# A change to a kernel

A Trainium2 kernel in Tile for eight cores. Each change is traced through the code before it is run; then its result is given, and at the end why.

## The inputs

From the reference program:

~~~python
kernel_name = 'mk_flamingo_gated_d1_seqx_r2_3557a7'
~~~

The reference program's inputs, by name, type and shape, before any split over the cores:

~~~text
x: bfloat16 [16, 512, 512]
ctx_1024: bfloat16 [16, 512, 512]
g_xattn: bfloat16 [1]
g_ffn: bfloat16 [1]
L0_xattn_Wq: bfloat16 [512, 1024]
L0_xattn_Wk: bfloat16 [512, 1024]
L0_xattn_Wv: bfloat16 [512, 1024]
L0_xattn_Wo: bfloat16 [1024, 512]
L0_ffn_W_r: bfloat16 [512, 512]
L0_ffn_W_k: bfloat16 [512, 512]
L0_ffn_W_v: bfloat16 [512, 512]
L0_ffn_mu_r: bfloat16 [512]
L0_ffn_mu_k: bfloat16 [512]
~~~

## The kernel

This version passes the check below.

~~~python
from concourse import mybir
import concourse.bass as bass
from concourse.libnrt import PhysicalAddress, get_dma_mask_from_physical, logical_to_physical_core_id
F32 = mybir.dt.float32
BF = mybir.dt.bfloat16
I32 = mybir.dt.int32
AF = mybir.ActivationFunctionType
ALU = mybir.AluOpType
B = 2
S = 512
D = 512
H = 16
NP = 8
VW = 66
EPS = 1e-5
CLAMP = 60.0
def input_shard_spec():
    ax = ("core_a", "core_b", "hbm")
    return {"x": (ax, None, None), "ctx_1024": (ax, None, None)}
def kernel(tc, ins, outs):
    nc = tc.nc
    out = outs[0]
    x_d, c_d = ins["x"], ins["ctx_1024"]
    groups = [list(range(8))]
    with (
        tc.sbuf_pool(name="const", bufs=1) as cst,
        tc.sbuf_pool(name="work", bufs=2) as wk,
        tc.sbuf_pool(name="recv", bufs=1) as rp,
        tc.psum_pool(name="ps_s", bufs=2) as ps_s,
        tc.psum_pool(name="ps_m", bufs=2) as ps_m,
        tc.psum_pool(name="ps_o", bufs=1) as ps_o,
        tc.psum_pool(name="ps_t", bufs=1) as ps_t,
    ):
        x_sb = [cst.tile([128, 4, D], BF, name=f"x{b}") for b in range(B)]
        c_sb = [wk.tile([128, 4, D], BF, name="raw", bufs=3) for b in range(B)]
        wq = cst.tile([128, 4, 1024], BF, name="wq")
        wk_ = cst.tile([128, 4, 1024], BF, name="wk_")
        wv = cst.tile([128, 4, 1024], BF, name="wv")
        wo = cst.tile([128, 8, D], BF, name="wo")
        wfrT = cst.tile([128, 4, 4, 128], BF, name="wfrT")
        wfkT = cst.tile([128, 4, 4, 128], BF, name="wfkT")
        wfvT = cst.tile([128, 4, 4, 128], BF, name="wfvT")
        def load_act(dst, src, b, lo=0, hi=4):
            nc.sync.dma_start(out=dst[:, lo:hi, :],
                              in_=src[b].rearrange("(t p) d -> p t d", p=128)[:, lo:hi, :])
        def load_w(dst, name, lo=None, hi=None):
            src = ins[name].rearrange("(c p) n -> p c n", p=128)
            if lo is None:
                nc.sync.dma_start(out=dst[:], in_=src)
            else:
                nc.sync.dma_start(out=dst[:, :, lo:hi], in_=src[:, :, lo:hi])
        load_act(c_sb[0], c_d, 0, 0, 2)
        load_act(c_sb[0], c_d, 0, 2, 4)
        load_w(wk_, "L0_xattn_Wk", 0, 256)
        load_act(x_sb[0], x_d, 0)
        load_w(wk_, "L0_xattn_Wk", 256, 512)
        load_w(wq, "L0_xattn_Wq", 0, 512)
        load_w(wv, "L0_xattn_Wv", 0, 512)
        load_w(wk_, "L0_xattn_Wk", 512, 1024)
        load_w(wq, "L0_xattn_Wq", 512, 1024)
        load_w(wv, "L0_xattn_Wv", 512, 1024)
        mu = cst.tile([128, 2, 4], BF, name="mu")
        g_raw = cst.tile([128, 2], BF, name="g_raw")
        wfk = wk.tile([128, 4, D], BF, name="raw", bufs=3)
        load_w(wfk, "L0_ffn_W_k")
        load_act(c_sb[1], c_d, 1)
        load_act(x_sb[1], x_d, 1)
        load_w(wo, "L0_xattn_Wo")
        nc.sync.dma_start(out=mu[:, 0, :], in_=ins["L0_ffn_mu_r"].rearrange("(c p) -> p c", p=128))
        nc.sync.dma_start(out=mu[:, 1, :], in_=ins["L0_ffn_mu_k"].rearrange("(c p) -> p c", p=128))
        nc.sync.dma_start(out=g_raw[:, 0:1], in_=ins["g_xattn"][:].partition_broadcast(128))
        nc.sync.dma_start(out=g_raw[:, 1:2], in_=ins["g_ffn"][:].partition_broadcast(128))
        wfr = wk.tile([128, 4, D], BF, name="raw", bufs=3)
        load_w(wfr, "L0_ffn_W_r")
        wfv = wk.tile([128, 4, D], BF, name="raw", bufs=3)
        load_w(wfv, "L0_ffn_W_v")
        ident = cst.tile([128, 128], BF, name="ident")
        nc.gpsimd.memset(ident[:], 1.0)
        nc.gpsimd.affine_select(ident[:], ident[:], [[-1, 128]], ALU.is_equal, 0.0,
                                base=0, channel_multiplier=1)
        vaug = [cst.tile([128, 4, H, VW], BF, name=f"vaug{b}") for b in range(B)]
        nc.gpsimd.memset(vaug[0][:, :, :, 64:66], 1.0)
        band = cst.tile([128, 2, 384], BF, name="band")
        nc.gpsimd.memset(band[:], 8.0 * CLAMP)
        for lo, sgn in ((0, -1), (256, 1)):
            blk = band[:, :, lo:lo + 128]
            nc.gpsimd.affine_select(blk, blk, [[0, 2], [sgn, 128]], ALU.is_ge, -16384.0,
                                    base=0, channel_multiplier=-sgn)
        nc.gpsimd.memset(vaug[1][:, :, :, 64:66], 1.0)
        every = [rp.tile([128, 7, D], BF, name=f"every{i}") for i in range(4)]
        for e in every:
            nc.gpsimd.memset(e[:].rearrange("p r d -> p (r d)").bitcast(F32), 0.0)
        mub = cst.tile([128, 2, 4, 128], BF, name="mub")
        gt = cst.tile([128, 2], F32, name="gt")
        rcs = cst.tile([128, 32, 4], F32, name="rcs")
        def small_consts():
            nc.gpsimd.tensor_copy(mub[:], mu[:].unsqueeze(3).to_broadcast([128, 2, 4, 128]))
            nc.scalar.activation(gt[:], g_raw[:], AF.Tanh)
            nc.vector.tensor_scalar(gt[:, 1:2], gt[:, 1:2], 0.5, None, ALU.mult)
        def rstd_ops(var, n, res):
            h = wk.tile([128, n], F32, name=f"nv{n}", bufs=3)
            y = wk.tile([128, n], F32, name=f"ny{n}", bufs=4)
            q = wk.tile([128, n], F32, name=f"nq{n}", bufs=3)
            res.append(y)
            yield nc.vector.tensor_scalar(h[:], var, 0.5, 0.5 * EPS, ALU.mult, ALU.add)
            yield nc.vector.tensor_scalar(y[:].bitcast(I32), h[:].bitcast(I32), -0.5, float(0x5F3759DF - 0x400000),
                                          ALU.mult, ALU.add)
            for _ in range(2):
                if n == 1:
                    yield nc.vector.scalar_tensor_tensor(q[:], y[:], y[:], h[:], ALU.mult, ALU.mult)
                else:
                    yield nc.vector.tensor_tensor(q[:], y[:], y[:], ALU.mult)
                    yield nc.vector.tensor_tensor(q[:], q[:], h[:], ALU.mult)
                yield nc.vector.scalar_tensor_tensor(y[:], q[:], 1.5, y[:], ALU.subtract, ALU.mult)
        def transpose_block(dst, src, on_act=False):
            pt = ps_t.tile([128, 512], BF, name="pt")
            for c in range(4):
                nc.tensor.transpose(pt[:, c * 128:(c + 1) * 128], src[:, c * 128:(c + 1) * 128], ident[:])
            res = pt[:, 0:512].rearrange("p (c t) -> p c t", c=4)
            if on_act:
                nc.scalar.activation(dst, res, AF.Copy)
            else:
                nc.vector.tensor_copy(dst, res)
        def stats(mv, src):
            st = wk.tile([128, 6], F32, name="st")
            nc.vector.bn_stats(st[:], src)
            nc.vector.bn_aggr(mv, st[:])
        cT = [None] * B
        xnT = [None] * B
        def flip_many(dst, srcs, pt, act, scale=None):
            for k, src in enumerate(srcs):
                for c in range(4):
                    o = k * 512 + c * 128
                    nc.tensor.transpose(pt[:, o:o + 128], src[:, c * 128:(c + 1) * 128], ident[:])
            n = len(srcs)
            res = pt.rearrange("p (t c q) -> p t c q", t=n, c=4)
            if act:
                nc.scalar.activation(dst[:, 0:act], res[:, 0:act], AF.Copy, scale=1.0 if scale is None else scale)
            if act < n:
                nc.vector.tensor_copy(dst[:, act:n], res[:, act:n])
        def flip_pair(dst, srcs, act, scale=None):
            pt = ps_m.tile([128, 512], F32, name="pm")[:].bitcast(BF)
            flip_many(dst, srcs, pt, act, scale)
        def prep_c(b, t):
            if cT[b] is None:
                cT[b] = wk.tile([128, 4, 4, 128], BF, name="cT")
            flip_pair(cT[b][:, t:t + 2], [c_sb[b][:, t + k, :] for k in range(2)], 2)
        mv4 = {}
        def prep_x_ops(b, t, g=2):
            mv = wk.tile([128, g, 2], F32, name=f"mv{g}", bufs=2)
            sts = []
            for k in range(g):
                st = wk.tile([128, 6], F32, name="st", bufs=4)
                yield nc.vector.bn_stats(st[:], x_sb[b][:, t + k, :])
                sts.append(st)
            for k in range(g):
                yield nc.vector.bn_aggr(mv[:, k, :], sts[k][:])
            res = []
            for k in range(0, g, 2):
                mvs[b, t + k] = (mv[:, k:k + 2, :], res, k)
            yield from rstd_ops(mv[:, :, 1], g, res)
        mvs = {}
        def norm_x_ops(b, t):
            mv, (rs,), o = mvs[b, t]
            xn = wk.tile([128, 2, D], BF, name="xn2")
            mvs[b, t] = xn
            for k in range(2):
                yield nc.vector.tensor_scalar(xn[:, k, :], x_sb[b][:, t + k, :], mv[:, k, 0:1], rs[:, o + k:o + k + 1],
                                              ALU.subtract, ALU.mult)
        def prep_x(b, t, act=1):
            if xnT[b] is None:
                xnT[b] = wk.tile([128, 4, 4, 128], BF, name="xnT")
            xn = mvs.pop((b, t))
            flip_pair(xnT[b][:, t:t + 2], [xn[:, k, :] for k in range(2)], act)
        def transpose_weight(raw, dst, t, scale=None):
            flip_pair(dst[:, t:t + 2], [raw[:, t + k, :] for k in range(2)], 2, scale)
        def proj_v(b, t, n):
            pm = ps_m.tile([128, 512], F32, name="pm")
            for c in range(4):
                nc.tensor.matmul(pm[:], lhsT=cT[b][:, t, c, :],
                                 rhs=wv[:, c, n * 512:(n + 1) * 512], start=c == 0, stop=c == 3)
            nc.scalar.activation(vaug[b][:, t, n * 8:(n + 1) * 8, 0:64],
                                 pm[:].rearrange("p (h d) -> p h d", h=8), AF.Copy)
        kT, qT = {}, {}
        def proj(dst, nm, w, src, b, p):
            pm = ps_m.tile([128, 512], F32, name="pm")
            for c in range(4):
                nc.tensor.matmul(pm[:].rearrange("p (t q) -> p t q", t=4), lhsT=w[:, c, p * 128:(p + 1) * 128],
                                 rhs=src[b][:, :, c, :],
                                 start=c == 0, stop=c == 3)
            t = wk.tile([128, S], BF, name=nm, bufs=12)
            nc.scalar.activation(t[:], pm[:], AF.Copy)
            dst[b, p] = t
        def proj_k(b, p):
            proj(kT, "kT", wk_, cT, b, p)
        def proj_q(b, p):
            proj(qT, "qT", wq, xnT, b, p)
        def kblocks(i):
            return [j for j in (i - 1, i, i + 1) if 0 <= j < 4]
        def scores(b, i, p):
            js = kblocks(i)
            w = 128 * len(js)
            k, q = kT[b, p], qT[b, p]
            sp = ps_s.tile([128, 2, 512], F32, name="sp")
            for n, j in enumerate(js):
                for h in range(2):
                    nc.tensor.matmul(sp[:, h, n * 128:(n + 1) * 128],
                                     lhsT=k[64 * h:64 * h + 64, j * 128:(j + 1) * 128],
                                     rhs=q[64 * h:64 * h + 64, i * 128:(i + 1) * 128], start=True, stop=True)
            return sp
        def clamp(b, i, p, sp):
            w = 128 * len(kblocks(i))
            sc = wk.tile([128, 2, 384], F32, name="sc", bufs=3)
            off = 128 if i == 0 else 0
            nc.vector.scalar_tensor_tensor(sc[:, :, 0:w], sp[:, :, 0:w], -8.0 * CLAMP,
                                           band[:, :, off:off + w], ALU.max, ALU.min)
            return sc
        def expo(b, i, p, sc):
            w = 128 * len(kblocks(i))
            PT = wk.tile([128, 2, 384], BF, name="PT", bufs=4)
            nc.scalar.activation(PT[:, :, 0:w], sc[:, :, 0:w], AF.Exp, scale=0.125)
            return PT
        ons, pos, ots = {}, {}, {}
        def attend(b, i, p, PT):
            js = kblocks(i)
            r = b * 4 + i
            if p == 0:
                ons[r] = wk.tile([128, 1024], BF, name="on", bufs=2)
            if p % 2 == 0:
                pos[r] = ps_o.tile([128, 4, 65], F32, name="po")
            po = pos[r]
            for h in range(2):
                for n, j in enumerate(js):
                    nc.tensor.matmul(po[:, 2 * (p % 2) + h, :], lhsT=PT[:, h, n * 128:(n + 1) * 128],
                                     rhs=vaug[b][:, j, 2 * p + h, 0:65],
                                     start=n == 0, stop=n == len(js) - 1)
        def recip(b, i, p):
            r = b * 4 + i
            nc.vector.reciprocal(rcs[:, r * 4 + p // 2, :].unsqueeze(2), pos[r][:, :, 64:65])
        def scale(b, i, p):
            r = b * 4 + i
            g = p // 2
            rc = rcs[:, r * 4 + g, :].unsqueeze(2)
            nc.vector.tensor_tensor(ons[r][:, g * 256:(g + 1) * 256].rearrange("p (h d) -> p h d", h=4),
                                    pos[r][:, :, 0:64], rc.to_broadcast([128, 4, 64]), ALU.mult)
        def flip_on(r, half):
            if half == 0:
                ots[r] = wk.tile([128, 8, 128], BF, name="ot", bufs=2)
            transpose_block(ots[r][:, 4 * half:4 * half + 4, :], ons[r][:, 512 * half:512 * half + 512], on_act=True)
        x1s = {}
        x2T = {}
        mixed, kss, sgs = {}, {}, {}
        def out_proj(b, t, part=(0, 8)):
            r = b * 4 + t
            if part[0] == 0:
                pms[r] = ps_m.tile([128, 512], F32, name="pm")
            for p in range(*part):
                nc.tensor.matmul(pms[r][:], lhsT=ots[r][:, p, :], rhs=wo[:, p, :],
                                 start=p == 0, stop=p == NP - 1)
        pms, xns = {}, {}
        def norm2_ops(b, t):
            r = b * 4 + t
            x1 = wk.tile([128, D], F32, name="x1", bufs=3)
            x1s[r] = x1
            yield nc.vector.scalar_tensor_tensor(x1[:], pms.pop(r)[:], gt[:, 0:1], x_sb[b][:, t, :], ALU.mult, ALU.add)
            st = wk.tile([128, 6], F32, name="st", bufs=4)
            yield nc.vector.bn_stats(st[:], x1[:])
            mv = wk.tile([128, 2], F32, name="mv1", bufs=4)
            yield nc.vector.bn_aggr(mv[:], st[:])
            res = []
            yield from rstd_ops(mv[:, 1:2], 1, res)
            xn = wk.tile([128, D], BF, name="xn", bufs=2)
            xns[r] = xn
            yield nc.vector.tensor_scalar(xn[:], x1[:], mv[:, 0:1], res[0][:], ALU.subtract, ALU.mult)
        def turn(b, t):
            r = b * 4 + t
            x2 = wk.tile([128, 4, 130], BF, name="x2T", bufs=2)
            if t == 0:
                nc.gpsimd.memset(x2[:, :, 0:2], 0.0)
            else:
                nc.vector.tensor_copy(x2[:, :, 0:2], x2T[r - 1][:, :, 128:130])
            transpose_block(x2[:, :, 2:130], xns.pop(r)[:], on_act=True)
            x2T[r] = x2
        def mix_ops(b, t):
            r = b * 4 + t
            cur = x2T[r][:, :, 2:130]
            prv = x2T[r][:, :, 1:129]
            df = wk.tile([128, 4, 128], BF, name="df", bufs=2)
            yield nc.vector.tensor_tensor(df[:], cur, prv, ALU.subtract)
            xr = wk.tile([128, 4, 128], BF, name="xr", bufs=2)
            xk = wk.tile([128, 4, 128], BF, name="xk", bufs=2)
            if r >= 6:
                yield nc.vector.tensor_tensor(xk[:], df[:], mub[:, 1], ALU.mult)
                yield nc.vector.tensor_tensor(xk[:], xk[:], prv, ALU.add)
            else:
                nc.gpsimd.tensor_tensor(xk[:], df[:], mub[:, 1], ALU.mult)
                nc.gpsimd.tensor_tensor(xk[:], xk[:], prv, ALU.add)
            nc.gpsimd.tensor_tensor(xr[:], df[:], mub[:, 0], ALU.mult)
            nc.gpsimd.tensor_tensor(xr[:], xr[:], prv, ALU.add)
            mixed[r] = (xr, xk)
        def ffn_k(b, t):
            xr, xk = mixed[b * 4 + t]
            pk = ps_m.tile([128, 512], F32, name="pm")
            for n in range(4):
                for c in range(4):
                    nc.tensor.matmul(pk[:, n * 128:(n + 1) * 128], lhsT=wfkT[:, n, c, :],
                                     rhs=xk[:, c, :], start=c == 0, stop=c == 3)
            ks = wk.tile([128, 512], BF, name="ks")
            ka = wk.tile([128, 512], F32, name="ka", bufs=1)
            if b * 4 + t == 7:
                nc.scalar.activation(ka[:, 0:256], pk[:, 0:256], AF.Relu)
                nc.vector.tensor_scalar(ka[:, 256:512], pk[:, 256:512], 0.0, None, ALU.max)
                nc.scalar.activation(ks[:, 0:256], ka[:, 0:256], AF.Square)
                nc.vector.tensor_tensor(ks[:, 256:512], ka[:, 256:512], ka[:, 256:512], ALU.mult)
            else:
                nc.scalar.activation(ka[:], pk[:], AF.Relu)
                nc.scalar.activation(ks[:], ka[:], AF.Square)
            kss[b * 4 + t] = ks
        def ffn_r(b, t):
            xr, xk = mixed[b * 4 + t]
            pr = ps_m.tile([128, 512], F32, name="pm")
            for c in range(4):
                nc.tensor.matmul(pr[:].rearrange("p (t q) -> p t q", t=4), lhsT=xr[:, c, :], rhs=wfrT[:, :, c, :],
                                 start=c == 0, stop=c == 3)
            sg = wk.tile([128, D], F32, name="sg")
            nc.scalar.activation(sg[:], pr[:], AF.Tanh, scale=0.5)
            sgs[b * 4 + t] = sg
        def ffn_v(b, t):
            ks = kss.pop(b * 4 + t)
            pv = ps_m.tile([128, 512], F32, name="pm")
            for c in range(4):
                nc.tensor.matmul(pv[:].rearrange("p (t q) -> p t q", t=4), lhsT=ks[:, c * 128:(c + 1) * 128],
                                 rhs=wfvT[:, :, c, :], start=c == 0, stop=c == 3)
            pms[b * 4 + t] = pv
        def finish_ops(b, t):
            sg, pv = sgs.pop(b * 4 + t), pms.pop(b * 4 + t)
            yield nc.vector.scalar_tensor_tensor(sg[:], sg[:], 1.0, pv[:], ALU.add, ALU.mult)
            y = wk.tile([128, D], BF, name="y")
            ys[b * 4 + t] = y
            (nc.vector if b * 4 + t == 7 else nc.gpsimd).tensor_tensor(y[:], sg[:], x1s[b * 4 + t][:], ALU.add)
        ys = {}
        outv = out.rearrange("(r b) s d -> b s r d", r=8)
        def gather(cc, b, t, y):
            rows = slice(t * 128, (t + 1) * 128)
            nc.sync.dma_start(out=outv[b, rows, 0, :], in_=y[:])
            for arm in tc.SwitchCoreId([mybir.EngineType.Pool], n=256):
                first = arm.logical - arm.logical % 8
                phys = [logical_to_physical_core_id(first + r, arm.node_id_4, trn_type="TRN2") for r in range(8)]
                masks = [get_dma_mask_from_physical(p, phys[0]) for p in phys]
                r = arm.logical % 8
                if r:
                    to = PhysicalAddress.from_phys(phys[0])
                    cc.remote_dma(every[t][:, r - 1, :], y[:], remote_sem=cc.sems[t], pid=to.pnc,
                                  routing_id=to.rid, dma_engine_mask=masks[r])
                else:
                    if t == 0:
                        cc.wait_entry_barrier(synchronizes=[e[:] for e in every])
                    inc = sum(bin(m).count("1") for m in masks[1:])
                    cc.wait_inc(cc.sems[t], inc, acquire=[every[t][:]])
            nc.sync.dma_start(out=outv[b, rows, 1:8, :], in_=every[t][:])
        def gathers():
            for b in range(B):
                yield
                with tc.collective(replica_groups=groups, shared_outs=[e[:] for e in every], sems=4,
                                   stream=f"post{b}") as cc:
                    for t in range(4):
                        if t:
                            yield
                        gather(cc, b, t, ys.pop(b * 4 + t))
            yield
        gath = gathers()
        next(gath)
        NU = 64
        units = [(r // 4, r % 4, p) for r in range(8) for p in range(NP)]
        Z, M, ends = {}, {}, set()
        def put(where, n, *fs):
            where.setdefault(n, []).extend(fs)
        def micro(n, gen, plan):
            for k, count in enumerate(plan):
                put(M, n + k, *[lambda: next(gen, None)] * count)
        def warm(k):
            pt = ps_t.tile([128, 512], BF, name="pt")
            for _ in range(k):
                nc.tensor.transpose(pt[:, 0:128], ident[:], ident[:])
        L = lambda f, *a: (lambda: f(*a))
        K, Q, V = (lambda b, p: L(proj_k, b, p)), (lambda b, p: L(proj_q, b, p)), (lambda b, t, h: L(proj_v, b, t, h))
        W = lambda raw, dst, t: L(transpose_weight, raw, dst, t, gt[:, 1:2] if raw is wfv else None)
        plan = {
            0: (Q(0, 2), Q(0, 3), K(0, 4), Q(0, 4)),
            1: (K(0, 5), Q(0, 5), V(0, 0, 1)),
            2: (K(0, 6), Q(0, 6), K(0, 7), Q(0, 7)),
            3: (V(0, 1, 1), V(0, 2, 0), L(prep_c, 1, 0), L(prep_c, 1, 2)),
            4: (V(0, 2, 1), L(prep_x, 1, 0), L(prep_x, 1, 2), W(wfk, wfkT, 0), small_consts),
            5: (W(wfk, wfkT, 2), K(1, 0), Q(1, 0)),
            6: (V(0, 3, 0), W(wfr, wfrT, 0)),
            7: (V(0, 3, 1), W(wfr, wfrT, 2), K(1, 1)),
            8: (W(wfv, wfvT, 0), W(wfv, wfvT, 2), Q(1, 1), K(1, 2), Q(1, 2)),
            9: (K(1, 3), Q(1, 3)),
            12: (K(1, 4), Q(1, 4)),
            13: (K(1, 5), Q(1, 5), V(1, 0, 0)),
            14: (V(1, 1, 0),),
            15: (K(1, 6),),
            16: (Q(1, 6), K(1, 7)),
            17: (Q(1, 7), V(1, 0, 1)),
            18: (V(1, 1, 1),),
            19: (V(1, 2, 0),),
            20: (V(1, 2, 1),),
            23: (V(1, 3, 0),),
            24: (V(1, 3, 1),),
        }
        for d, work in plan.items():
            put(Z, d, *work)
        micro(1, prep_x_ops(1, 0), (12,))
        micro(2, norm_x_ops(1, 0), (2,))
        micro(2, prep_x_ops(1, 2), (12,))
        micro(3, norm_x_ops(1, 2), (2,))
        for r in range(8):
            b, t = r // 4, r % 4
            n = 4 * r
            Z.setdefault(n + 3, []).insert(1, L(flip_on, r, 0))
            if r < 7:
                put(Z, n + 5, L(flip_on, r, 1))
                put(Z, n + 6, L(out_proj, b, t))
                micro(n + 7, norm2_ops(b, t), (5, 5))
                if r < 6:
                    Z.setdefault(n + 9, []).insert(0, L(turn, b, t))
                    micro(n + 10, mix_ops(b, t), (4,))
                    Z.setdefault(n + 11, []).extend([L(ffn_k, b, t), L(ffn_r, b, t)])
                    put(Z, n + 12, L(ffn_v, b, t))
                    micro(n + 13, finish_ops(b, t), (2,))
                    ends.add(n + 13)
                else:
                    put(Z, 32, L(turn, b, t))
                    micro(33, mix_ops(b, t), (4,))
                    put(Z, 33, L(ffn_k, b, t), L(ffn_r, b, t), L(ffn_v, b, t))
                    micro(34, finish_ops(b, t), (2,))
                    ends.add(34)
            else:
                put(Z, 32, L(out_proj, b, t, (0, 4)), L(flip_on, r, 1), L(out_proj, b, t, (4, 8)))
                micro(33, norm2_ops(b, t), (11,))
                put(Z, 33, L(turn, b, t), L(warm, 20))
                micro(34, mix_ops(b, t), (4,))
                put(Z, 34, L(ffn_k, b, t), L(ffn_r, b, t), L(ffn_v, b, t))
                micro(35, finish_ops(b, t), (2,))
                ends.add(35)
        E = mybir.EngineType
        with tc.manual_schedule(engines={E.PE, E.Activation, E.DVE, E.Pool}):
            warm(24)
            cT[0] = wk.tile([128, 4, 4, 128], BF, name="cT")
            for t in (0, 2):
                pt = ps_s.tile([128, 2, 512], F32, name="sp")[:, 0, :].bitcast(BF)
                flip_many(cT[0][:, t:t + 2], [c_sb[0][:, t + k, :] for k in range(2)], pt, 2 - t)
            for _ in prep_x_ops(0, 0, 4):
                pass
            for t in (0, 2):
                for _ in norm_x_ops(0, t):
                    pass
            for p in range(4):
                proj_k(0, p)
            proj_v(0, 0, 0)
            proj_v(0, 1, 0)
            prep_x(0, 0, 2)
            prep_x(0, 2, 0)
            proj_q(0, 0)
            proj_q(0, 1)
            PTs = {}
            for d in range(max(ends) + 1):
                now = units[2 * d:2 * d + 2]
                prev = units[2 * d - 2:2 * d] if d else []
                sps = [scores(*u) for u in now]
                todo = list(Z.get(d, ()))
                small = list(M.get(d, ()))
                def one():
                    if small:
                        small.pop(0)()
                scs = []
                for u, sp in zip(now, sps):
                    scs.append(clamp(*u, sp))
                    one()
                if now:
                    PTs[now[0]] = expo(*now[0], scs[0])
                while small and not now:
                    one()
                if todo:
                    todo.pop(0)()
                for u in prev:
                    attend(*u, PTs.pop(u))
                if prev:
                    recip(*prev[1])
                    one()
                    scale(*prev[1])
                while small:
                    one()
                if now:
                    PTs[now[1]] = expo(*now[1], scs[1])
                for f in todo:
                    f()
                if d in ends:
                    next(gath)
~~~

## The check

Each version is built for the chip and then run in the instruction-level simulator with its race detector on. The run must end, and the outputs must be finite and agree with the reference within bounds. A version can fail by a data race, a semaphore race, a deadlock, NaN or inf, wrong values, a read of memory that it has not written, or a refusal by the build. The simulator fills memory that was never written with NaN and refuses most reads of bytes that still belong to an earlier tile. Tile gives a tile its slot at its first write; tiles of one tag take their slots in the order in which the code first writes them, while other ready work may be reordered; a deadlock over slots is found when the kernel is built.

## Change 1, to the kernel above

~~~diff
--- before.py
+++ after.py
@@ -14,6 +14,7 @@
 VW = 66
 EPS = 1e-5
 CLAMP = 60.0
+SUM_LO, SUM_HI = 1e-18, 1e25
 def input_shard_spec():
     ax = ("core_a", "core_b", "hbm")
     return {"x": (ax, None, None), "ctx_1024": (ax, None, None)}
@@ -90,6 +91,10 @@
         every = [rp.tile([128, 7, D], BF, name=f"every{i}") for i in range(4)]
         for e in every:
             nc.gpsimd.memset(e[:].rearrange("p r d -> p (r d)").bitcast(F32), 0.0)
+        ones = cst.tile([128, 128], BF, name="ones")
+        nc.gpsimd.memset(ones[:], 1.0)
+        flags = cst.tile([128, 8, 4], F32, name="flags")
+        flag = cst.tile([128, 1], I32, name="flag")
         mub = cst.tile([128, 2, 4, 128], BF, name="mub")
         gt = cst.tile([128, 2], F32, name="gt")
         rcs = cst.tile([128, 32, 4], F32, name="rcs")
@@ -358,14 +363,32 @@
                     inc = sum(bin(m).count("1") for m in masks[1:])
                     cc.wait_inc(cc.sems[t], inc, acquire=[every[t][:]])
             nc.sync.dma_start(out=outv[b, rows, 1:8, :], in_=every[t][:])
+        mine = cst.tile([128, 4], F32, name="mine")
+        def check_sums():
+            ext = wk.tile([128, 2], F32, name="ext", bufs=1)
+            sums = rcs[:].rearrange("p a b -> p (a b)")
+            nc.vector.tensor_reduce(ext[:, 0:1], sums, mybir.AxisListType.X, ALU.max)
+            nc.vector.tensor_reduce(ext[:, 1:2], sums, mybir.AxisListType.X, ALU.min)
+            nc.vector.tensor_scalar(ext[:, 0:1], ext[:, 0:1], 1.0 / SUM_LO, None, ALU.is_gt)
+            bad = wk.tile([128, 1], BF, name="bad", bufs=1)
+            nc.vector.scalar_tensor_tensor(bad[:], ext[:, 1:2], 1.0 / SUM_HI, ext[:, 0:1], ALU.is_lt, ALU.add)
+            cnt = ps_s.tile([128, 2, 512], F32, name="sp")
+            nc.tensor.matmul(cnt[:, 0, 0:1], lhsT=ones[:], rhs=bad[:], start=True, stop=True)
+            nc.vector.tensor_copy(mine[:], cnt[:, 0, 0:1].to_broadcast([128, 4]))
+        def share_flag(cc):
+            cc.remote_dma_broadcast_einops(flags[:], mine[:], remote_sem=cc.sems[4], repeat="R p f -> S p R f")
+            cc.wait_inc(cc.sems[4], 16, acquire=[flags[:]])
         def gathers():
             for b in range(B):
                 yield
-                with tc.collective(replica_groups=groups, shared_outs=[e[:] for e in every], sems=4,
+                shared = [e[:] for e in every] + ([flags[:]] if b else [])
+                with tc.collective(replica_groups=groups, shared_outs=shared, sems=4 + b,
                                    stream=f"post{b}") as cc:
                     for t in range(4):
                         if t:
                             yield
+                        if b and t == 3:
+                            share_flag(cc)
                         gather(cc, b, t, ys.pop(b * 4 + t))
             yield
         gath = gathers()
@@ -437,6 +460,7 @@
                     ends.add(34)
             else:
                 put(Z, 32, L(out_proj, b, t, (0, 4)), L(flip_on, r, 1), L(out_proj, b, t, (4, 8)))
+                put(Z, 32, check_sums)
                 micro(33, norm2_ops(b, t), (11,))
                 put(Z, 33, L(turn, b, t), L(warm, 20))
                 micro(34, mix_ops(b, t), (4,))
@@ -497,3 +521,84 @@
                     f()
                 if d in ends:
                     next(gath)
+        worst = wk.tile([128, 1], F32, name="worst", bufs=1)
+        nc.vector.tensor_reduce(worst[:], flags[:], mybir.AxisListType.XY, ALU.max)
+        nc.vector.tensor_copy(flag[:], worst[:])
+        again = nc.values_load(flag[0:1, 0:1], min_val=0, max_val=256)
+        def true_max_scores(b, i, p):
+            js = kblocks(i)
+            w = 128 * len(js)
+            k, q = kT[b, p], qT[b, p]
+            sp = ps_s.tile([128, 2, 512], F32, name="sp")
+            for h in range(2):
+                nc.tensor.matmul(sp[:, h, 0:w], lhsT=q[64 * h:64 * h + 64, i * 128:(i + 1) * 128],
+                                 rhs=k[64 * h:64 * h + 64, js[0] * 128:js[0] * 128 + w], start=True, stop=True)
+            sc = wk.tile([128, 2, 384], F32, name="sc", bufs=3)
+            nc.vector.tensor_copy(sc[:, :, 0:w], sp[:, :, 0:w])
+            for j, sgn in ((i - 1, 1), (i + 1, -1)):
+                if 0 <= j < 4:
+                    lo = 0 if j < i else w - 128
+                    blk = sc[:, :, lo:lo + 128]
+                    nc.gpsimd.affine_select(blk, blk, [[0, 2], [sgn, 128]], ALU.is_ge, -3e38,
+                                            base=0, channel_multiplier=-sgn)
+            mx = wk.tile([128, 2], F32, name="mx", bufs=1)
+            nc.vector.tensor_reduce(mx[:], sc[:, :, 0:w], mybir.AxisListType.X, ALU.max)
+            nc.vector.tensor_scalar(mx[:], mx[:], -0.125, None, ALU.mult)
+            P = wk.tile([128, 2, 384], BF, name="PT", bufs=4)
+            PT = wk.tile([128, 2, 384], BF, name="PT", bufs=4)
+            for h in range(2):
+                nc.scalar.activation(P[:, h, 0:w], sc[:, h, 0:w], AF.Exp, bias=mx[:, h:h + 1], scale=0.125)
+                pt = ps_t.tile([128, 512], BF, name="pt")
+                for n in range(len(js)):
+                    nc.tensor.transpose(pt[:, n * 128:(n + 1) * 128], P[:, h, n * 128:(n + 1) * 128], ident[:])
+                nc.vector.tensor_copy(PT[:, h, 0:w], pt[:, 0:w])
+            return PT
+        def drain(ops):
+            for _ in ops:
+                pass
+        def all_again():
+            for b in range(B):
+                cT[b] = xnT[b] = None
+                raw = wk.tile([128, 4, D], BF, name="raw", bufs=3)
+                load_act(raw, c_d, b)
+                c_sb[b] = raw
+                for t in (0, 2):
+                    prep_c(b, t)
+                    drain(prep_x_ops(b, t))
+                    drain(norm_x_ops(b, t))
+                    prep_x(b, t)
+                for p in range(NP):
+                    proj_k(b, p)
+                    proj_q(b, p)
+                for t in range(4):
+                    r = b * 4 + t
+                    for p in range(NP):
+                        attend(b, t, p, true_max_scores(b, t, p))
+                        if p % 2:
+                            recip(b, t, p)
+                            scale(b, t, p)
+                    flip_on(r, 0)
+                    flip_on(r, 1)
+                    out_proj(b, t)
+                    drain(norm2_ops(b, t))
+                    turn(b, t)
+                    drain(mix_ops(b, t))
+                    ffn_k(b, t)
+                    ffn_r(b, t)
+                    ffn_v(b, t)
+                    drain(finish_ops(b, t))
+                    y = ys.pop(r)
+                    rows = slice(t * 128, (t + 1) * 128)
+                    for half in range(2):
+                        cols = slice(half * 256, half * 256 + 256)
+                        part = wk.tile([128, 4, 128], BF, name="df", bufs=2)[:, 0:2, :].rearrange("p a b -> p (a b)")
+                        nc.vector.tensor_copy(part, y[:, cols])
+                        wide = wk.tile([128, 4, D], BF, name="raw", bufs=3)
+                        got = wide[:].rearrange("p a d -> p (a d)").rearrange("p (r d) -> p r d", r=8)
+                        with tc.collective(replica_groups=groups, shared_outs=[got], sems=1) as cc:
+                            cc.remote_dma_broadcast_einops(got, part, remote_sem=cc.sems[0],
+                                                           repeat="R p f -> S p R f")
+                            cc.wait_inc(cc.sems[0], 16, acquire=[got])
+                        nc.sync.dma_start(out=outv[b, rows, :, cols], in_=got)
+        with tc.If(again > 0):
+            all_again()
~~~

### Trace

1. Hunks in order.
 - `SUM_LO, SUM_HI`: two Python constants.
 - New const tiles: `ones` [128,128] BF with a Pool memset, `flags` [128,8,4] F32, `flag` [128,1] I32.
 - `mine` [128,4] F32; `check_sums` (tags `ext`, `bad`, `sp`); `share_flag` on `cc.sems[4]`; the second collective gets `flags` and 5 semaphores.
 - `put(Z, 32, check_sums)` in the r = 7 branch.
 - After the schedule: `worst`, `flag`, `values_load`, and `tc.If(again > 0)` around `all_again`, which reuses most work tags, all PSUM tags and 16 one-semaphore collectives.

2. Is there SBUF space? The total is close, so bytes are needed.
 - Const: x 8192, wq/wk_/wv 24576, wo 8192, three transposed weights 12288, ident 256, vaug 16896, band 1536, mub 2048, rcs 512, small tiles about 96. Sum 74592.
 - Work: raw 12288, statistics about 1344, cT and xnT 16384, xn2 4096, kT and qT 24576, sc 9216, PT 6144, on and ot 8192, x1 6144, xn 2048, x2T 2080 to 2112, df/xr/xk 6144, ks 2048, ka 2048, sg 4096, y 2048. Sum about 108.9 thousand.
 - Recv: 4 × 7168 = 28672.
 - Total about 212190. The Trainium skill's SBUF page gives about 208 KiB usable.
 - Added: 256 + 128 + 32 + 32 in const, and ext, bad, worst, mx at 32 each: 576. The new total is near 212770, a little under. `part` borrows `df` and `wide` borrows `raw`, so they add nothing. It fits, narrowly.

3. Does `check_sums` read `rcs` before all of it is written? `units` has 64 entries, so d = 31 issues units 62 and 63, and d = 32 has them as `prev`. There `recip(*prev[1])` writes `rcs[:, 31, :]`. Over 8 rows × 4 pairs all 32 entries are written. `Z[32]` holds several items ahead of `check_sums`; only its first is popped before `attend`. `check_sums` is last in `for f in todo`, after `recip`. No element is read unwritten.

4. Are its operands legal and its numbers right? `sums` is [128,128] F32 in SBUF. Max above 1e18 gives 1, min below 1e-25 gives 1, so `bad` is 0 to 2, exact in BF. The matmul with `ones` gives at most 256, which matches `max_val=256`. `ones` is memset earlier on Pool. `cnt` is one `sp` tile of two banks; ps_s 4 + ps_m 2 + ps_o 1 + ps_t 1 = 8 banks still. At d = 32 no `scores` runs, so both `sp` slots drain through the clamps of d = 31. The copy reads only `cnt[:, 0, 0:1]`, which the matmul wrote. VectorE reads PSUM and writes SBUF; a single PSUM input is allowed.

5. Can the in-order streams lock at d = 32? VectorE computes `bad`, then waits for one matmul. That matmul follows `out_proj(..., (4, 8))` on PE, which needs `flip_on(7, 1)`; its source `ons[7]` was last written by `scale` earlier in the same trip. Nothing in that chain waits on a later VectorE instruction.

6. When does `share_flag` run? `ends` is 13, 17, 21, 25, 29, 33, 34, 35. The initial `next` stops at the first yield. Trip 13 opens the first collective and trip 25 closes it; 29 opens the second with `sems=5`, and 33 and 34 do t = 1 and 2. Trip 35 does `share_flag`, then the t = 3 gather, then leaves the collective. `mine` was written at d = 32, so it exists. Index 4 is distinct from `cc.sems[t]` for t = 0 to 3, so no gather increment of this second collective can meet its wait.

7. Could the cores wait on each other there? Every core sends its broadcast before its `wait_inc(cc.sems[4], 16, ...)`, outside `SwitchCoreId`. No send depends on another core's t = 3 gather. The count 16 for eight senders means two increments each; the broadcast's internals are not printed, though the later collectives use the same count. The root's explicit `wait_entry_barrier` names only `every`. Is `flags` then unprotected? It is in `shared_outs`, it has no earlier local access on any core, and its only reader follows `acquire=[flags[:]]`. No overwritten reader exists.

8. Who writes `flags` before the reduction? Eight senders with a [128,4] block each fill [128,8,4] through `S p R f`. `worst` reduces XY to [128,1], `flag` converts it to an integer, and `values_load` reads partition 0. All cores see the same maximum, so they take the same branch and the collectives in the `If` stay matched.

9. Would the branch run? It needs a softmax sum below 1e-18 or above 1e25. Nothing printed makes the drawn inputs do that, and the passing kernel agrees with the reference on ordinary sums. The branch must nevertheless be built.

10. Do the slots in `all_again` close on themselves?
 - `kT` and `qT` take 8 of 12 slots per b; the older ones are finished.
 - In `true_max_scores`, P is written before PT, matching their `tile()` order; 4 slots.
 - `pt` has one slot: two or three transposes, then the copy to `PT`, then the next h.
 - `po` has one slot: `scale` at odd p precedes the next even `attend`.
 - `pm`: `out_proj` holds one until `norm2_ops`; `ffn_v` one until `finish_ops`; two slots suffice.
 - `x2T`: two slots, and t reads only t − 1.
 - `raw`: the context load is done with after `prep_c`, and each `wide` frees after its output DMA.
 No cycle appears.

11. Are its other reads sound? `x_sb`, `vaug`, `wo`, `gt`, `mub` and the transposed weights persist in const. `prep_x_ops(b, t)` uses g = 2, whose tags already exist, and `norm_x_ops` unpacks one result. The scores matmul is at most 384 columns, within one bank per h. The masks keep key ≥ query on the left block and key ≤ query on the right, the transposed form of `band`. `affine_select` works on `sc` in SBUF, so Pool never touches PSUM. The Exp bias is a [128,1] F32 column. Legal.

12. Weighing. No certain fault was found. The riskiest new access is the remote write into `flags`: closed by `shared_outs` on entry and `acquire=[flags[:]]` before the reduction. What remains is the narrow SBUF margin of step 2 and a builder that might reject collectives inside `tc.If`, on which the printed lines are silent. The forecast is a pass.

Verdict before the run: it passes the check (chance of passing: 69 in 100).

### Result

The version passed the check.

## Why change 1 passed

A near version deadlocked:

~~~text
concourse.bass_interp.DeadlockException: Deadlock detected!
Tile pm_3797 (needed by I-3798, InstMatmult from kernel.py::376) is waiting for a slot of tag 'pm' (without tag= or offset=, a tile's tag is its name) of pool 'ps_m' (bufs=2); all of that tag's slots are held by pm_3752, pm_3776.
If the tiles on a line above must be live at the same time, raise bufs= for their tag or give some of them another tag.
Core 0, ins I-3799, InstTensorCopy from kernel.py::377 deadlocked waiting for instruction I-3798, InstMatmult from kernel.py::376 to complete in instruction I-3799
[cut]
~~~

From that version to this one:

~~~diff
--- before.py
+++ after.py
@@ -373,7 +373,7 @@
             bad = wk.tile([128, 1], BF, name="bad", bufs=1)
             nc.vector.scalar_tensor_tensor(bad[:], ext[:, 1:2], 1.0 / SUM_HI, ext[:, 0:1], ALU.is_lt, ALU.add)
-            pm = ps_m.tile([128, 512], F32, name="pm")
-            nc.tensor.matmul(pm[:, 0:1], lhsT=ones[:], rhs=bad[:], start=True, stop=True)
-            nc.vector.tensor_copy(mine[:], pm[:, 0:1].to_broadcast([128, 4]))
+            cnt = ps_s.tile([128, 2, 512], F32, name="sp")
+            nc.tensor.matmul(cnt[:, 0, 0:1], lhsT=ones[:], rhs=bad[:], start=True, stop=True)
+            nc.vector.tensor_copy(mine[:], cnt[:, 0, 0:1].to_broadcast([128, 4]))
         def share_flag(cc):
             cc.remote_dma_broadcast_einops(flags[:], mine[:], remote_sem=cc.sems[4], repeat="R p f -> S p R f")
~~~

The riskiest spot was PSUM slots at trip 32, not the remote write. When `check_sums` runs there, both `pm` slots are taken. `ffn_v(1, 1)` is in `Z[32]` and its tile is first read by `finish_ops` at 33. `out_proj(1, 3)` also runs in `Z[32]`, and its tile is first read by `norm2_ops` at 33.

In the near version the count took a third `pm`. Its matmul waits for a slot. The copy into `mine` waits for that matmul, and it precedes on VectorE the trip-33 instructions that would free either slot. The schedule is manual, so VectorE cannot go past it. The message fits: pm_3797 waits, pm_3752 and pm_3776 hold both slots, and I-3799, an InstTensorCopy, waits on I-3798. The message does not name the holders' code, but in the order of the code those two are the last `pm` tiles written before the count's, and every earlier `pm` tile has been read by then.

The line `cnt = ps_s.tile([128, 2, 512], F32, name="sp")` avoids this. At 32 `now` is empty, so no `scores` runs, and the two `sp` tiles of trip 31 were read by that trip's clamps, earlier on VectorE. The deciding rule, a slot held until its last reader, comes from the message and the code's order. The deadlock was found at build; no chip run is shown.

The trace in hindsight. The forecast was right. Step 4 decided it: "no `scores` runs, so both `sp` slots drain through the clamps of d = 31" is the reason it builds. Step 5 traced VectorE's wait for the matmul but did not list which PSUM slots are held at d = 32; the `pm` hazard went unseen and needed no closing here. Recounted: 212190 bytes, 576 added, eight PSUM banks, 16 collectives and the `ends` list all hold. 

Step 7 rested on the broadcast's unprinted internals; each sender adds 2, so 16 is right, and the wait only declares the count. Steps 9 and 12 rested on guesses about the inputs and the builder. The pass shows that collectives inside `tc.If` build; whether the branch ran is not shown.

To carry over. When a tile is added to a PSUM tag inside a manually ordered schedule, list which of that tag's tiles are still unread at that trip, and whether the new tile's reader precedes their readers on the same engine.
